# A change to a kernel

A Trainium2 kernel in Tile for eight cores. Each change is traced through the code before it is run; then its result is given, and at the end why.

## The inputs

From the reference program:

~~~python
kernel_name = 'mk_adaln_d1_jaxref_r8_4649f5'
~~~

The reference program's inputs, by name, type and shape, before any split over the cores:

~~~text
L0_attn_x: bfloat16 [4, 512, 256]
L0_attn_attn_norm_w: bfloat16 [256]
L0_attn_ffn_norm_w: bfloat16 [256]
L0_attn_w_qkv: bfloat16 [768, 256]
L0_attn_w_o: bfloat16 [256, 256]
L0_attn_w_up: bfloat16 [1024, 256]
L0_attn_w_down: bfloat16 [256, 512]
L0_ffn_Wg: bfloat16 [704, 256]
L0_ffn_Wu: bfloat16 [704, 256]
L0_ffn_Wd: bfloat16 [256, 704]
L0_ffn_Wr: bfloat16 [8, 256]
L0_ffn_Ag: bfloat16 [8, 16, 256]
L0_ffn_Bg: bfloat16 [8, 704, 16]
L0_ffn_Au: bfloat16 [8, 16, 256]
L0_ffn_Bu: bfloat16 [8, 704, 16]
L0_ffn_Ad: bfloat16 [8, 16, 704]
L0_ffn_Bd: bfloat16 [8, 256, 16]
L0_c: bfloat16 [4, 256]
L0_wmod: bfloat16 [256, 1536]
~~~

## The kernel

This version passes the check below.

~~~python
import ml_dtypes
import numpy as np
from concourse import mybir
from concourse.bass import MemoryType
BF = mybir.dt.bfloat16
F32 = mybir.dt.float32
F16 = mybir.dt.float16
ALU = mybir.AluOpType
ACT = mybir.ActivationFunctionType
AX = mybir.AxisListType
NEG = -1.0e30
EPS = 1e-5
def input_shard_spec():
    return {
        "L0_attn_x": (("core_a", "core_b"), "hbm", None),
        "L0_c": (("core_a", "core_b"), None),
    }
def _consts():
    p = np.arange(128)
    ident = np.eye(128)
    p32 = np.arange(32)
    tri = np.where(p32[None, :] > (p % 32)[:, None], NEG, 0.0)
    i32 = (p32[None, :] == (p % 32)[:, None]) * 1.0
    ones = np.ones((128, 128))
    lm = [np.where(p[None, :] > (p % 32)[:, None] + 32 * ch, NEG, 0.0) for ch in range(4)]
    half = (p // 4) % 2
    inv = 1.0 / 10000.0 ** ((p % 4) * 2 / 8.0)
    ang = inv[:, None] * p[None, :]
    cos = np.cos(ang)
    sin = np.sin(ang) * np.where(half == 1, 1.0, -1.0)[:, None]
    pm = ((p[:, None] // 8) % 4 == np.arange(4)[None, :]).astype(np.float64)
    iota = np.tile(np.repeat(np.arange(8.0), 16), (128, 1))
    bfc = np.concatenate([ident, tri, i32, ones] + lm, 1).astype(ml_dtypes.bfloat16)
    f32c = np.concatenate([cos, sin, pm, iota], 1).astype(np.float32)
    return bfc, f32c
def kernel(tc, ins, outs):
    nc = tc.nc
    V, S, G, T = nc.vector, nc.scalar, nc.gpsimd, nc.tensor
    out = outs[0]
    bfc, f32c = _consts()
    cb_d = nc.inline_tensor(bfc, name="cbf")
    cf_d = nc.inline_tensor(f32c, name="cf32")
    with (
        tc.sbuf_pool(name="w", bufs=1) as W,
        tc.sbuf_pool(name="a", bufs=1) as A,
        tc.sbuf_pool(name="r", bufs=3) as R,
        tc.psum_pool(name="ps", bufs=2) as P,
        nc.allow_non_contiguous_dma(reason="small loads"),
    ):
        def wt(name, shape, dt=BF):
            return W.tile(shape, dt, name=name)
        def at(name, shape, dt=BF):
            return A.tile(shape, dt, name=name)
        def bank(dt=F32):
            return P.tile([128, 512 if dt == F32 else 1024], dt, name="mm", bufs=4)
        def bank2():
            return P.tile([128, 2, 512], F32, name="s", bufs=2)
        D = nc.sync.dma_start
        cT = wt("cT", [128, 2])
        D(out=cT[:], in_=ins["L0_c"][:, :].rearrange("o (k p) -> p (o k)", p=128))
        x_sb = wt("x_sb", [128, 2, 256])
        nc.scalar.dma_start(out=x_sb[:], in_=ins["L0_attn_x"][:, :, :].rearrange("o (b p) d -> p (o b) d", p=128))
        wmod = wt("wmod", [128, 2, 1536])
        wsrc = ins["L0_wmod"][:, :].rearrange("(k p) n -> p k n", p=128)
        D(out=wmod[:, :, 0:512], in_=wsrc[:, :, 0:512])
        cbf = wt("cbf", [128, 832])
        D(out=cbf[:, 0:128], in_=cb_d[:, 0:128])
        nw = wt("nw", [128, 4])
        D(out=nw[:, 0:2], in_=ins["L0_attn_attn_norm_w"][:].rearrange("(k p) -> p k", p=128))
        D(out=nw[:, 2:4], in_=ins["L0_attn_ffn_norm_w"][:].rearrange("(k p) -> p k", p=128))
        def load(name, key, shape, pat, **kw):
            t = wt(name, shape)
            D(out=t[:], in_=ins[key][:, :].rearrange(pat, **kw))
            return t
        qkv_n = load("qkv_n", "L0_attn_w_qkv", [128, 6, 256], "(c p) h -> p c h", p=128)
        cf = wt("cf", [128, 388], F32)
        D(out=cf[:], in_=cf_d[:, :])
        D(out=cbf[:, 128:832], in_=cb_d[:, 128:832])
        D(out=wmod[:, :, 512:1536], in_=wsrc[:, :, 512:1536])
        wo_n = load("wo_n", "L0_attn_w_o", [128, 2, 256], "(c p) h -> p c h", p=128)
        up_n = load("up_n", "L0_attn_w_up", [128, 8, 256], "(c p) h -> p c h", p=128)
        dn_n = load("dn_n", "L0_attn_w_down", [128, 2, 512], "(c p) h -> p c h", p=128)
        wr_n = wt("wr_n", [8, 256])
        D(out=wr_n[:], in_=ins["L0_ffn_Wr"][:, :])
        ag_n = wt("ag_n", [128, 256])
        D(out=ag_n[:], in_=ins["L0_ffn_Ag"][:, :, :].rearrange("e r d -> (e r) d"))
        au_n = wt("au_n", [128, 256])
        D(out=au_n[:], in_=ins["L0_ffn_Au"][:, :, :].rearrange("e r d -> (e r) d"))
        def load704(name, key):
            t = wt(name, [128, 6, 256])
            D(out=t[:, 0:5, :], in_=ins[key][0:640, :].rearrange("(c p) h -> p c h", p=128))
            D(out=t[0:64, 5, :], in_=ins[key][640:704, :])
            return t
        wg_n = load704("wg_n", "L0_ffn_Wg")
        wu_n = load704("wu_n", "L0_ffn_Wu")
        def loadB(name, key):
            t = wt(name, [128, 6, 8, 16])
            for c in range(6):
                n = 128 if c < 5 else 64
                D(out=t[0:n, c], in_=ins[key][:, c * 128:c * 128 + n, :].rearrange("e f r -> f e r"))
            return t
        bg_n = loadB("bg_n", "L0_ffn_Bg")
        bu_n = loadB("bu_n", "L0_ffn_Bu")
        wd_n = load("wd_n", "L0_ffn_Wd", [128, 2, 704], "(c p) h -> p c h", p=128)
        ad_n = wt("ad_n", [128, 704])
        D(out=ad_n[:], in_=ins["L0_ffn_Ad"][:, :, :].rearrange("e r d -> (e r) d"))
        bd_n = wt("bd_n", [128, 2, 8, 16])
        for c in range(2):
            D(out=bd_n[:, c], in_=ins["L0_ffn_Bd"][:, c * 128:c * 128 + 128, :].rearrange("e f r -> f e r"))
        ident, tri, i32, ones = cbf[:, 0:128], cbf[:, 128:160], cbf[:, 160:192], cbf[:, 192:320]
        cosT, sinT, pm, iota = cf[:, 0:128], cf[:, 128:256], cf[:, 256:260], cf[:, 260:388]
        mhalf = wt("mhalf", [128, 1], F32)
        G.memset(mhalf[:], -0.5)
        def rstd(dst, var):
            t = R.tile([128, 1], F32, name="ve")
            V.tensor_scalar(t[:], var, EPS, None, ALU.add)
            G.tensor_tensor(dst, t[:], mhalf[:], ALU.pow)
        def mean_rstd(src, nm):
            st = R.tile([128, 6], F32, name="st")
            V.bn_stats(st[:], src)
            mv = R.tile([128, 2], F32, name="mv" + nm)
            V.bn_aggr(mv[:], st[:])
            rs = R.tile([128, 1], F32, name="rs" + nm)
            rstd(rs[:], mv[:, 1:2])
            return mv, rs
        th = at("th", [128, 2], F32)
        S.activation(th[:], cT[:], ACT.Tanh, scale=0.5)
        sc = at("sc", [128, 2], F32)
        V.tensor_scalar(sc[:], th[:], 1.0, 0.5, ALU.add, ALU.mult)
        V.tensor_tensor(sc[:], sc[:], cT[:], ALU.mult)
        shi = at("shi", [128, 2], F16)
        V.tensor_copy(shi[:], sc[:])
        shb = at("shb", [128, 4, 128], F16)
        for k in range(2):
            V.tensor_copy(shb[:, k], shi[:, k:k + 1].to_broadcast([128, 128]))
        pmod = bank()
        for i in range(2):
            T.matmul(pmod[:], lhsT=shb[:, i], rhs=wmod[:, i, 0:512], start=i == 0, stop=i == 1)
        stats = [mean_rstd(x_sb[:, b], "a") for b in range(2)]
        idh = wt("idh", [128, 128], F16)
        V.tensor_copy(idh[:], ident)
        nwf = wt("nwf", [128, 4], F32)
        G.tensor_copy(nwf[:], nw[:])
        ca1 = at("ca1", [128, 256], F32)
        V.tensor_scalar(ca1[:], pmod[:, 256:512], 1.0, None, ALU.add)
        flip = [0]
        def trans(dst, srcs, mult=None, pt=None):
            n = sum(s.shape[0] for s in srcs)
            k = srcs[0].shape[1]
            if pt is None:
                pt = bank(BF)
            o = 0
            for s in srcs:
                T.transpose(pt[0:k, o:o + s.shape[0]], s, ident[0:s.shape[0], 0:s.shape[0]])
                o += s.shape[0]
            flip[0] ^= 1
            if mult is not None:
                V.tensor_scalar(dst, pt[0:k, 0:n], mult, None, ALU.mult)
            elif flip[0]:
                S.copy(dst, pt[0:k, 0:n])
            else:
                V.tensor_copy(dst, pt[0:k, 0:n])
        qkvT = at("qkvT", [128, 2, 768])
        for kc in range(2):
            trans(qkvT[:, kc], [qkv_n[:, c, kc * 128:kc * 128 + 128] for c in range(6)])
        rotT = at("rotT", [128, 2, 512])
        for kc in range(2):
            a = qkvT[:, kc, 0:512].rearrange("p (h s d) -> p h s d", s=2, d=4)
            r = rotT[:, kc].rearrange("p (h s d) -> p h s d", s=2, d=4)
            for s in range(2):
                G.tensor_copy(r[:, :, s], a[:, :, 1 - s])
        def rms(dst, src):
            jk = R.tile([128, 256], F32, name="jk")
            ss = R.tile([128, 1], F32, name="ss")
            S.activation(jk[:], src, ACT.Square, scale=1.0 / 16, accum_out=ss[:])
            rs = R.tile([128, 1], F32, name="rsq")
            rstd(rs[:], ss[:])
            V.tensor_scalar(dst, src, rs[:], None, ALU.mult)
        def to_feature(dst, ts, src, scale, bias=None):
            pt = bank(F16)
            for kc in range(2):
                T.transpose(pt[:, kc * 128:kc * 128 + 128], src[:, kc * 128:kc * 128 + 128], idh[:])
            if bias is None:
                V.tensor_scalar(dst[:, 0, ts], pt[:, 0:128], scale[:, 0:1], None, ALU.mult)
                S.activation(dst[:, 1, ts], pt[:, 128:256], ACT.Copy, scale=scale[:, 1:2])
            else:
                V.tensor_scalar(dst[:, 0, ts], pt[:, 0:128], scale[:, 0:1], bias[:, 0:1], ALU.mult, ALU.add)
                S.activation(dst[:, 1, ts], pt[:, 128:256], ACT.Identity, scale=scale[:, 1:2], bias=bias[:, 1:2])
        TS = [slice(0, 128), slice(128, 256)]
        h = at("h", [128, 2, 256], F32)
        hT = at("hT", [128, 2, 256], F16)
        for b in range(2):
            mv, rs = stats[b]
            xn = R.tile([128, 256], F32, name="xn")
            V.scalar_tensor_tensor(xn[:], x_sb[:, b], mv[:, 0:1], ca1[:], ALU.subtract, ALU.mult)
            V.scalar_tensor_tensor(h[:, b], xn[:], rs[:], pmod[:, 0:256], ALU.mult, ALU.add)
            hn = R.tile([128, 256], F16, name="hn")
            rms(hn[:], h[:, b])
            to_feature(hT, TS[b], hn, nwf[:, 0:2])
        qkT = at("qkT", [128, 4, 256], F16)
        mqk = at("mqk", [128, 4, 2, 4, 128], F16)
        for c in (2, 0, 3, 1):
            pa = bank()
            for w, o in ((qkvT, 0), (rotT, 256)):
                for kc in range(2):
                    T.matmul(pa[:, o:o + 256], lhsT=w[:, kc, c * 128:c * 128 + 128], rhs=hT[:, kc], start=kc == 0, stop=kc == 1)
            t1 = R.tile([128, 2, 128], F32, name="t1")
            V.tensor_tensor(t1[:], pa[:, 0:256].rearrange("p (b t) -> p b t", b=2), cosT.unsqueeze(1).to_broadcast([128, 2, 128]), ALU.mult)
            t2 = R.tile([128, 2, 128], F32, name="t2")
            V.tensor_tensor(t2[:], pa[:, 256:512].rearrange("p (b t) -> p b t", b=2), sinT.unsqueeze(1).to_broadcast([128, 2, 128]), ALU.mult)
            E = V if c >= 2 else G
            E.tensor_tensor(qkT[:, c], t1[:].rearrange("p b t -> p (b t)"), t2[:].rearrange("p b t -> p (b t)"), ALU.add)
            q3 = qkT[:, c].rearrange("p (b t) -> p b t", b=2)
            for j in range(4):
                if c >= 2 and j < 2:
                    V.tensor_scalar(mqk[:, c, :, j], q3, pm[:, j:j + 1], None, ALU.mult)
                elif j >= 2:
                    S.activation(mqk[:, c, :, j], q3, ACT.Copy, scale=pm[:, j:j + 1])
                else:
                    G.tensor_scalar(mqk[:, c, :, j], q3, pm[:, j:j + 1], None, ALU.mult)
        v9 = at("v9", [128, 2, 32, 9], F16)
        G.memset(v9[:], 1.0)
        for b in range(2):
            pv = bank()
            for kc in range(2):
                T.matmul(pv[:, 0:256], lhsT=hT[:, kc, TS[b]], rhs=qkvT[:, kc, 512:768], start=kc == 0, stop=kc == 1)
            S.copy(v9[:, b, :, 0:8], pv[:, 0:256].rearrange("p (h d) -> p h d", d=8))
        GR = [slice(32 * g, 32 * g + 32) for g in range(4)]
        nm = at("nm", [128, 2, 2, 4, 4])
        dg = at("dg", [128, 2, 8, 4, 32])
        def pass1(dst, b, c, ch):
            n = 32 * ch + 32
            for ps in GR:
                T.matmul(dst[ps], lhsT=qkT[ps, c, b * 128 + 32 * ch:b * 128 + 32 * ch + 32], rhs=mqk[ps, 2 + c, b, :, 0:n], start=True, stop=False, skip_group_check=True)
            d4 = dst.rearrange("p (j k) -> p j k", j=4)
            for ps in GR:
                T.matmul(d4[ps, :, n - 32:n], lhsT=ident[ps, ps], rhs=tri[ps].unsqueeze(1).to_broadcast([32, 4, 32]), start=False, stop=True, skip_group_check=True)
        def rmax(dst, src, k):
            V.tensor_reduce(dst, src.rearrange("p (j k) -> p j k", k=k), AX.X, ALU.max, negate=True)
        def maxima(b):
            for c in range(2):
                xa = bank2()
                pass1(xa[:, 0], b, c, 3)
                rmax(nm[:, b, c, :, 3], xa[:, 0], 128)
                pass1(xa[:, 1, 0:384], b, c, 2)
                pass1(xa[:, 1, 384:512], b, c, 0)
                rmax(nm[:, b, c, :, 2], xa[:, 1, 0:384], 96)
                rmax(nm[:, b, c, :, 0], xa[:, 1, 384:512], 32)
            xb = bank()
            for c in range(2):
                pass1(xb[:, 256 * c:256 * c + 256], b, c, 1)
            V.tensor_reduce(nm[:, b, :, :, 1], xb[:].rearrange("p (c j k) -> p c j k", c=2, k=64), AX.X, ALU.max, negate=True)
            V.tensor_tensor(dg[:, b].rearrange("p a h q -> p (a h) q"), nm[:, b].rearrange("p c j h -> p (c j h)").unsqueeze(2).to_broadcast([128, 32, 32]),
                            i32.unsqueeze(1).to_broadcast([128, 32, 32]), ALU.mult)
        pTs = {}
        def probs(b, c, g2):
            if b not in pTs:
                pTs[b] = A.tile([128, 32, 128], F16, name="pT%d" % b)
            pT = pTs[b]
            s2 = bank2()
            for gi in range(2):
                ps = GR[g2 * 2 + gi]
                T.matmul(s2[:, gi], lhsT=ones[ps], rhs=dg[ps, b, 4 * c:4 * c + 4].rearrange("p j h q -> p (j h q)"), start=True, stop=False, skip_group_check=True)
            for ch in range(4):
                for gi in range(2):
                    ps = GR[g2 * 2 + gi]
                    T.matmul(s2[:, gi].rearrange("p (j h q) -> p j h q", j=4, h=4)[:, :, ch], lhsT=cbf[ps, 320 + 128 * ch:448 + 128 * ch],
                             rhs=i32[ps].unsqueeze(1).to_broadcast([32, 4, 32]), start=False, stop=False, skip_group_check=True)
            for gi in range(2):
                ps = GR[g2 * 2 + gi]
                T.matmul(s2[:, gi], lhsT=qkT[ps, 2 + c, TS[b]], rhs=mqk[ps, c, b], start=False, stop=True, skip_group_check=True)
            h0 = c * 16 + g2 * 8
            S.activation(pT[:, h0:h0 + 8].rearrange("p a k -> p (a k)"), s2[:].rearrange("p a k -> p (a k)"), ACT.Exp, scale=8 ** -0.5)
        ctxT = at("ctxT", [128, 2, 256], F16)
        woT = at("woT", [128, 2, 256])
        upT = at("upT", [128, 2, 1024])
        dnT = at("dnT", [128, 4, 256])
        x2 = at("x2", [128, 2, 256], F32)
        x2T = at("x2T", [128, 2, 256], F16)
        def context(b):
            pT = pTs[b]
            cx = bank()
            for hh in range(32):
                T.matmul(cx[:, hh * 9:hh * 9 + 9], lhsT=pT[:, hh], rhs=v9[:, b, hh], start=True, stop=True)
            cx3 = cx[:, 0:288].rearrange("p (h d) -> p h d", d=9)
            rc = R.tile([128, 32, 1], F32, name="rc")
            V.reciprocal(rc[:], cx3[:, :, 8:9])
            cn = R.tile([128, 256], F16, name="cn")
            V.tensor_tensor(cn[:].rearrange("p (h d) -> p h d", d=8), cx3[:, :, 0:8], rc[:].to_broadcast([128, 32, 8]), ALU.mult)
            pt = bank(F16)
            for kc in range(2):
                T.transpose(pt[:, kc * 128:kc * 128 + 128], cn[:, kc * 128:kc * 128 + 128], idh[:])
            V.tensor_copy(ctxT[:, :, TS[b]], pt[:, 0:256].rearrange("p (k t) -> p k t", k=2))
            po = bank()
            for kc in range(2):
                T.matmul(po[:, 0:256], lhsT=ctxT[:, kc, TS[b]], rhs=woT[:, kc], start=kc == 0, stop=kc == 1)
            V.tensor_tensor(x2[:, b], h[:, b], po[:, 0:256], ALU.add)
            hn = R.tile([128, 256], F16, name="hn")
            rms(hn[:], x2[:, b])
            to_feature(x2T, TS[b], hn, nwf[:, 2:4])
        maxima(0)
        probs(0, 0, 0)
        probs(0, 0, 1)
        maxima(1)
        probs(0, 1, 0)
        probs(0, 1, 1)
        for kc in range(2):
            trans(woT[:, kc], [wo_n[:, c, kc * 128:kc * 128 + 128] for c in range(2)])
        context(0)
        for c in range(2):
            for g2 in range(2):
                probs(1, c, g2)
        context(1)
        V.tensor_tensor(sc[:], sc[:], shi[:], ALU.subtract)
        for k in range(2):
            V.tensor_copy(shb[:, 2 + k], sc[:, k:k + 1].to_broadcast([128, 128]))
        gs = []
        for o in (512, 1280):
            pg = bank()
            for i in range(4):
                T.matmul(pg[:, 0:256], lhsT=shb[:, i], rhs=wmod[:, i % 2, o:o + 256], start=i == 0, stop=i == 3)
            gr = R.tile([128, 256], F32, name="gr")
            S.copy(gr[:], pg[:, 0:256])
            sg = R.tile([128, 256], F32, name="sg")
            G.tensor_scalar(sg[:], gr[:], 0.0, 2.0, ALU.is_ge, ALU.mult)
            G.tensor_scalar(sg[:], sg[:], -1.0, None, ALU.add)
            ab = R.tile([128, 256], F32, name="ab")
            V.scalar_tensor_tensor(ab[:], gr[:], -1.0, gr[:], ALU.mult, ALU.max)
            V.tensor_scalar(ab[:], ab[:], 0.25, None, ALU.max)
            gt = at("gate%d" % o, [128, 256], F32)
            G.tensor_tensor(gt[:], sg[:], ab[:], ALU.mult)
            gs.append(gt)
        ga, gb = gs
        mc = bank()
        for j, n in enumerate((3, 4)):
            for kc in range(2):
                for i in range(2):
                    T.matmul(mc[:, 2 * j + kc:2 * j + kc + 1], lhsT=wmod[:, i, n * 256 + kc * 128:n * 256 + kc * 128 + 128],
                             rhs=shi[:, i:i + 1], start=i == 0, stop=i == 1)
        modc = at("modc", [128, 4], F32)
        V.tensor_copy(modc[:, 0:2], mc[:, 0:2])
        V.tensor_scalar(modc[:, 2:4], mc[:, 2:4], 1.0, None, ALU.add)
        for kc in range(2):
            trans(upT[:, kc], [up_n[:, c, kc * 128:kc * 128 + 128] for c in range(8)])
        trans(dnT[:].rearrange("p a b -> p (a b)"), [dn_n[:, o, f * 128:f * 128 + 128] for f in range(4) for o in range(2)])
        aT = at("aT", [128, 4, 256], F16)
        xg = at("xg", [128, 2, 256], F32)
        x3 = at("x3", [128, 2, 256], F32)
        h2T = at("h2T", [128, 2, 256], F16)
        oh = at("oh", [128, 2, 2, 128])
        ow = at("ow", [128, 2, 2, 128])
        def mlp(b):
            G.tensor_tensor(xg[:, b], x2[:, b], ga[:], ALU.mult)
            G.tensor_tensor(xg[:, b], xg[:, b], x_sb[:, b], ALU.add)
            for f in range(4):
                pg = bank()
                for o, fo in ((0, f), (128, 4 + f)):
                    for kc in range(2):
                        T.matmul(pg[:, o:o + 128], lhsT=upT[:, kc, fo * 128:fo * 128 + 128], rhs=x2T[:, kc, TS[b]], start=kc == 0, stop=kc == 1)
                sg = R.tile([128, 128], F32, name="slu")
                S.activation(sg[:], pg[:, 0:128], ACT.Silu)
                V.scalar_tensor_tensor(aT[:, f, TS[b]], sg[:], 2.0 ** -6, pg[:, 128:256], ALU.mult, ALU.mult)
            pd = bank()
            for f in range(4):
                T.matmul(pd[:, 0:256], lhsT=aT[:, f, TS[b]], rhs=dnT[:, f], start=f == 0, stop=f == 3)
            t = R.tile([128, 256], F32, name="t3")
            V.scalar_tensor_tensor(t[:], pd[:, 0:256], 64.0, ga[:], ALU.mult, ALU.mult)
            V.tensor_tensor(x3[:, b], t[:], xg[:, b], ALU.add)
            mv, rs = mean_rstd(x3[:, b], "b")
            hn = R.tile([128, 256], F16, name="hn")
            V.tensor_scalar(hn[:], x3[:, b], mv[:, 0:1], rs[:], ALU.subtract, ALU.mult)
            to_feature(h2T, TS[b], hn, modc[:, 2:4], modc[:, 0:2])
        zT = at("zT", [128, 2, 2, 128], F16)
        zm = at("zm", [128, 2, 2, 2, 128])
        mw = at("mw", [128, 2, 2, 128])
        def router(b):
            pl = bank()
            for kc in range(2):
                T.matmul(pl[:, 0:8], lhsT=h2T[:, kc, TS[b]], rhs=arT[:, kc, 256:264], start=kc == 0, stop=kc == 1)
            m8 = R.tile([128, 8], F32, name="m8")
            V.max(m8[:], pl[:, 0:8])
            ix = R.tile([128, 8], mybir.dt.uint32, name="ix")
            V.max_index(ix[:], m8[:], pl[:, 0:8])
            ixf = R.tile([128, 8], F32, name="ixf")
            V.tensor_copy(ixf[:], ix[:])
            for k in range(2):
                V.tensor_scalar(oh[:, b, k], iota, ixf[:, k:k + 1], None, ALU.is_equal)
            pz = bank()
            for i in range(2):
                for kc in range(2):
                    T.matmul(pz[:, i * 128:i * 128 + 128], lhsT=arT[:, kc, i * 128:i * 128 + 128], rhs=h2T[:, kc, TS[b]], start=kc == 0, stop=kc == 1)
            S.copy(zT[:, b].rearrange("p a b -> p (a b)"), pz[:, 0:256])
            pm1 = bank()
            for k in range(2):
                T.matmul(pm1[:, k * 128:k * 128 + 128], lhsT=oh[:, b, k], rhs=ident, start=True, stop=True)
            V.tensor_tensor(zm[:, b], pm1[:, 0:256].rearrange("p (k t) -> p k t", k=2).unsqueeze(1).to_broadcast([128, 2, 2, 128]),
                            zT[:, b].unsqueeze(2).to_broadcast([128, 2, 2, 128]), ALU.mult)
            d8 = R.tile([128, 8], F32, name="d8")
            V.tensor_scalar(d8[:], m8[:], m8[:, 0:1], None, ALU.subtract)
            t8 = R.tile([128, 8], F32, name="t8")
            S.activation(t8[:], d8[:], ACT.Tanh, scale=0.5)
            u8 = R.tile([128, 8], F32, name="u8")
            V.tensor_scalar(u8[:], t8[:], -1.0, 1.0, ALU.mult, ALU.add)
            V.reciprocal(u8[:], u8[:])
            e8 = R.tile([128, 8], F32, name="e8")
            V.scalar_tensor_tensor(e8[:], t8[:], 1.0, u8[:], ALU.add, ALU.mult)
            sm = R.tile([128, 1], F32, name="sm")
            V.tensor_reduce(sm[:], e8[:], AX.X, ALU.add)
            V.reciprocal(sm[:], sm[:])
            V.tensor_scalar(e8[:, 0:2], e8[:, 0:2], sm[:], None, ALU.mult)
            for k in range(2):
                V.tensor_scalar(ow[:, b, k], iota, ixf[:, k:k + 1], e8[:, k:k + 1], ALU.is_equal, ALU.mult)
            pm2 = bank()
            for k in range(2):
                T.matmul(pm2[:, k * 128:k * 128 + 128], lhsT=ow[:, b, k], rhs=ident, start=True, stop=True)
            S.copy(mw[:, b].rearrange("p a b -> p (a b)"), pm2[:, 0:256])
        gT = at("gT", [128, 2, 704])
        uT = at("uT", [128, 2, 704])
        arT = at("arT", [128, 2, 264])
        bgT = at("bgT", [128, 704])
        buT = at("buT", [128, 704])
        wdT = at("wdT", [128, 6, 256])
        adT = at("adT", [128, 6, 128])
        bdT = at("bdT", [128, 256])
        mlp(0)
        for kc in range(2):
            ks = slice(kc * 128, kc * 128 + 128)
            trans(arT[:, kc], [ag_n[:, ks], au_n[:, ks], wr_n[:, ks]])
        router(0)
        mlp(1)
        router(1)
        for dst, src in ((gT, wg_n), (uT, wu_n)):
            for kc in range(2):
                trans(dst[:, kc], [src[0:(128 if c < 5 else 64), c, kc * 128:kc * 128 + 128] for c in range(6)])
        for dst, src in ((bgT, bg_n), (buT, bu_n)):
            trans(dst[:], [src[0:(128 if c < 5 else 64), c].rearrange("p e r -> p (e r)") for c in range(6)], mult=2.0)
        trans(adT[:, 0:5].rearrange("p a b -> p (a b)"), [ad_n[:, f * 128:f * 128 + 128] for f in range(5)])
        trans(adT[0:64, 5], [ad_n[:, 640:704]])
        trans(wdT[:, 0:4].rearrange("p a b -> p (a b)"), [wd_n[:, o, f * 128:f * 128 + 128] for f in range(4) for o in range(2)])
        trans(wdT[:, 4], [wd_n[:, o, 512:640] for o in range(2)])
        trans(wdT[0:64, 5], [wd_n[:, o, 640:704] for o in range(2)])
        trans(bdT[:], [bd_n[:, c].rearrange("p e r -> p (e r)") for c in range(2)], mult=2.0)
        hb = at("hb", [128, 2, 6, 128])
        hs = at("hs", [128, 2, 6, 256])
        mine = at("mine", [128, 2, 256])
        every = at("every", [128, 8, 512])
        def moe(b):
            pzd = bank()
            for f in range(6):
                n = 128 if f < 5 else 64
                fs = slice(f * 128, f * 128 + n)
                pk = bank2()
                pb = pk[:, 0]
                for i, w in enumerate((gT, uT)):
                    for kc in range(2):
                        T.matmul(pb[0:n, i * 128:i * 128 + 128], lhsT=w[:, kc, fs], rhs=h2T[:, kc, TS[b]], start=kc == 0, stop=kc == 1)
                sl = [pk[0:n, 1, 256 * i:256 * i + 256] for i in range(2)]
                zr = [zm[:, b, i].rearrange("p k t -> p (k t)") for i in range(2)]
                if n == 128:
                    b16 = R.tile([128, 2, 128], F16, name="b16")
                    S.copy(b16[:].rearrange("p a b -> p (a b)"), pb[:, 0:256])
                for i, (w, lb) in enumerate(((gT, bgT), (uT, buT))):
                    T.matmul(sl[i], lhsT=lb[:, fs], rhs=zr[i], start=True, stop=False)
                    if n == 128:
                        T.matmul(sl[i], lhsT=idh[:], rhs=b16[:, i].unsqueeze(1).to_broadcast([128, 2, 128]), start=False, stop=True)
                    else:
                        for kc in range(2):
                            T.matmul(sl[i], lhsT=w[:, kc, fs], rhs=h2T[:, kc, TS[b]].unsqueeze(1).to_broadcast([128, 2, 128]), start=False, stop=kc == 1)
                sg = R.tile([128, 128], F32, name="slu")
                S.activation(sg[0:n], pb[0:n, 0:128], ACT.Silu)
                V.tensor_tensor(hb[0:n, b, f], sg[0:n], pb[0:n, 128:256], ALU.mult)
                sk = R.tile([128, 256], F32, name="slk")
                S.activation(sk[0:n], pk[0:n, 1, 0:256], ACT.Silu)
                V.tensor_tensor(hs[0:n, b, f], sk[0:n], pk[0:n, 1, 256:512], ALU.mult)
                T.matmul(pzd[:, 0:256], lhsT=adT[0:n, f], rhs=hs[0:n, b, f], start=f == 0, stop=f == 5)
            pf = bank()
            for f in range(6):
                n = 128 if f < 5 else 64
                T.matmul(pf[:, 0:256], lhsT=hb[0:n, b, f], rhs=wdT[0:n, f], start=f == 0, stop=False)
            zd = R.tile([128, 2, 128], BF, name="zd")
            V.tensor_tensor(zd[:].rearrange("p a b -> p (a b)"), pzd[:, 0:256], mw[:, b].rearrange("p a b -> p (a b)"), ALU.mult)
            for k in range(2):
                T.matmul(pf[:, 0:256], lhsT=zd[:, k], rhs=bdT[:], start=False, stop=k == 1)
            t = R.tile([128, 256], F32, name="t3")
            V.tensor_tensor(t[:], pf[:, 0:256], gb[:], ALU.mult)
            V.tensor_tensor(mine[:, b], t[:], x3[:, b], ALU.add)
        for b in range(2):
            moe(b)
        with tc.collective(replica_groups=[list(range(8))], shared_outs=[every[:]], sems=1) as cc:
            (recv,) = cc.sems
            cc.remote_dma_broadcast_einops(every[:], mine[:].rearrange("p a b -> p (a b)"), remote_sem=recv, repeat="R p f -> S p R f")
            cc.wait_inc(recv, 16, acquire=[every[:]])
        nc.sync.dma_start(out=out[:, :, :].rearrange("b (h k p) d -> p (b h) k d", h=2, k=2), in_=every[:].rearrange("p r (k d) -> p r k d", k=2))
~~~

## The check

Each version is built for the chip and then run in the instruction-level simulator with its race detector on. The run must end, and the outputs must be finite and agree with the reference within bounds. A version can fail by a data race, a semaphore race, a deadlock, NaN or inf, wrong values, a read of memory that it has not written, or a refusal by the build. The simulator fills memory that was never written with NaN and refuses most reads of bytes that still belong to an earlier tile. Tile gives a tile its slot at its first write; tiles of one tag take their slots in the order in which the code first writes them, while other ready work may be reordered; a deadlock over slots is found when the kernel is built.

## Change 1, to the kernel above

~~~diff
--- before.py
+++ after.py
@@ -22,6 +22,8 @@
     tri = np.where(p32[None, :] > (p % 32)[:, None], NEG, 0.0)
     i32 = (p32[None, :] == (p % 32)[:, None]) * 1.0
     ones = np.ones((128, 128))
+    perm = np.zeros((128, 128))
+    perm[p ^ 4, p] = 1.0
     lm = [np.where(p[None, :] > (p % 32)[:, None] + 32 * ch, NEG, 0.0) for ch in range(4)]
     half = (p // 4) % 2
     inv = 1.0 / 10000.0 ** ((p % 4) * 2 / 8.0)
@@ -30,7 +32,7 @@
     sin = np.sin(ang) * np.where(half == 1, 1.0, -1.0)[:, None]
     pm = ((p[:, None] // 8) % 4 == np.arange(4)[None, :]).astype(np.float64)
     iota = np.tile(np.repeat(np.arange(8.0), 16), (128, 1))
-    bfc = np.concatenate([ident, tri, i32, ones] + lm, 1).astype(ml_dtypes.bfloat16)
+    bfc = np.concatenate([ident, perm, tri, i32, ones] + lm, 1).astype(ml_dtypes.bfloat16)
     f32c = np.concatenate([cos, sin, pm, iota], 1).astype(np.float32)
     return bfc, f32c
 def kernel(tc, ins, outs):
@@ -52,9 +54,9 @@
         def at(name, shape, dt=BF):
             return A.tile(shape, dt, name=name)
         def bank(dt=F32):
-            return P.tile([128, 512 if dt == F32 else 1024], dt, name="mm", bufs=4)
-        def bank2():
-            return P.tile([128, 2, 512], F32, name="s", bufs=2)
+            return P.tile([128, 512 if dt == F32 else 1024], dt, name="mm", bufs=7)
+        def wbank(dt=F32):
+            return P.tile([128, 512 if dt == F32 else 1024], dt, name="wt", bufs=1)
         D = nc.sync.dma_start
         cT = wt("cT", [128, 2])
         D(out=cT[:], in_=ins["L0_c"][:, :].rearrange("o (k p) -> p (o k)", p=128))
@@ -63,8 +65,8 @@
         wmod = wt("wmod", [128, 2, 1536])
         wsrc = ins["L0_wmod"][:, :].rearrange("(k p) n -> p k n", p=128)
         D(out=wmod[:, :, 0:512], in_=wsrc[:, :, 0:512])
-        cbf = wt("cbf", [128, 832])
-        D(out=cbf[:, 0:128], in_=cb_d[:, 0:128])
+        cbf = wt("cbf", [128, 960])
+        D(out=cbf[:, 0:256], in_=cb_d[:, 0:256])
         nw = wt("nw", [128, 4])
         D(out=nw[:, 0:2], in_=ins["L0_attn_attn_norm_w"][:].rearrange("(k p) -> p k", p=128))
         D(out=nw[:, 2:4], in_=ins["L0_attn_ffn_norm_w"][:].rearrange("(k p) -> p k", p=128))
@@ -75,7 +77,7 @@
         qkv_n = load("qkv_n", "L0_attn_w_qkv", [128, 6, 256], "(c p) h -> p c h", p=128)
         cf = wt("cf", [128, 388], F32)
         D(out=cf[:], in_=cf_d[:, :])
-        D(out=cbf[:, 128:832], in_=cb_d[:, 128:832])
+        D(out=cbf[:, 256:960], in_=cb_d[:, 256:960])
         D(out=wmod[:, :, 512:1536], in_=wsrc[:, :, 512:1536])
         wo_n = load("wo_n", "L0_attn_w_o", [128, 2, 256], "(c p) h -> p c h", p=128)
         up_n = load("up_n", "L0_attn_w_up", [128, 8, 256], "(c p) h -> p c h", p=128)
@@ -107,7 +109,7 @@
         bd_n = wt("bd_n", [128, 2, 8, 16])
         for c in range(2):
             D(out=bd_n[:, c], in_=ins["L0_ffn_Bd"][:, c * 128:c * 128 + 128, :].rearrange("e f r -> f e r"))
-        ident, tri, i32, ones = cbf[:, 0:128], cbf[:, 128:160], cbf[:, 160:192], cbf[:, 192:320]
+        ident, perm, tri, i32, ones = cbf[:, 0:128], cbf[:, 128:256], cbf[:, 256:288], cbf[:, 288:320], cbf[:, 320:448]
         cosT, sinT, pm, iota = cf[:, 0:128], cf[:, 128:256], cf[:, 256:260], cf[:, 260:388]
         mhalf = wt("mhalf", [128, 1], F32)
         G.memset(mhalf[:], -0.5)
@@ -144,11 +146,10 @@
         ca1 = at("ca1", [128, 256], F32)
         V.tensor_scalar(ca1[:], pmod[:, 256:512], 1.0, None, ALU.add)
         flip = [0]
-        def trans(dst, srcs, mult=None, pt=None):
+        def trans(dst, srcs, mult=None):
             n = sum(s.shape[0] for s in srcs)
             k = srcs[0].shape[1]
-            if pt is None:
-                pt = bank(BF)
+            pt = wbank(BF)
             o = 0
             for s in srcs:
                 T.transpose(pt[0:k, o:o + s.shape[0]], s, ident[0:s.shape[0], 0:s.shape[0]])
@@ -160,15 +161,6 @@
                 S.copy(dst, pt[0:k, 0:n])
             else:
                 V.tensor_copy(dst, pt[0:k, 0:n])
-        qkvT = at("qkvT", [128, 2, 768])
-        for kc in range(2):
-            trans(qkvT[:, kc], [qkv_n[:, c, kc * 128:kc * 128 + 128] for c in range(6)])
-        rotT = at("rotT", [128, 2, 512])
-        for kc in range(2):
-            a = qkvT[:, kc, 0:512].rearrange("p (h s d) -> p h s d", s=2, d=4)
-            r = rotT[:, kc].rearrange("p (h s d) -> p h s d", s=2, d=4)
-            for s in range(2):
-                G.tensor_copy(r[:, :, s], a[:, :, 1 - s])
         def rms(dst, src):
             jk = R.tile([128, 256], F32, name="jk")
             ss = R.tile([128, 1], F32, name="ss")
@@ -197,6 +189,20 @@
             hn = R.tile([128, 256], F16, name="hn")
             rms(hn[:], h[:, b])
             to_feature(hT, TS[b], hn, nwf[:, 0:2])
+        qkvT = at("qkvT", [128, 2, 768])
+        rotT = at("rotT", [128, 2, 512])
+        for kc in range(2):
+            ks = slice(kc * 128, kc * 128 + 128)
+            pt = bank(BF)
+            for c in range(6):
+                T.transpose(pt[:, c * 128:c * 128 + 128], qkv_n[:, c, ks], ident)
+            S.copy(qkvT[:, kc], pt[:, 0:768])
+        for kc in range(2):
+            ks = slice(kc * 128, kc * 128 + 128)
+            pr = bank()
+            for c in range(4):
+                T.matmul(pr[:, c * 128:c * 128 + 128], lhsT=qkv_n[:, c, ks], rhs=perm, start=True, stop=True)
+            S.copy(rotT[:, kc], pr[:])
         qkT = at("qkT", [128, 4, 256], F16)
         mqk = at("mqk", [128, 4, 2, 4, 128], F16)
         for c in (2, 0, 3, 1):
@@ -212,12 +218,10 @@
             E.tensor_tensor(qkT[:, c], t1[:].rearrange("p b t -> p (b t)"), t2[:].rearrange("p b t -> p (b t)"), ALU.add)
             q3 = qkT[:, c].rearrange("p (b t) -> p b t", b=2)
             for j in range(4):
-                if c >= 2 and j < 2:
+                if c >= 2:
                     V.tensor_scalar(mqk[:, c, :, j], q3, pm[:, j:j + 1], None, ALU.mult)
-                elif j >= 2:
+                else:
                     S.activation(mqk[:, c, :, j], q3, ACT.Copy, scale=pm[:, j:j + 1])
-                else:
-                    G.tensor_scalar(mqk[:, c, :, j], q3, pm[:, j:j + 1], None, ALU.mult)
         v9 = at("v9", [128, 2, 32, 9], F16)
         G.memset(v9[:], 1.0)
         for b in range(2):
@@ -237,40 +241,36 @@
                 T.matmul(d4[ps, :, n - 32:n], lhsT=ident[ps, ps], rhs=tri[ps].unsqueeze(1).to_broadcast([32, 4, 32]), start=False, stop=True, skip_group_check=True)
         def rmax(dst, src, k):
             V.tensor_reduce(dst, src.rearrange("p (j k) -> p j k", k=k), AX.X, ALU.max, negate=True)
-        def maxima(b):
-            for c in range(2):
-                xa = bank2()
-                pass1(xa[:, 0], b, c, 3)
-                rmax(nm[:, b, c, :, 3], xa[:, 0], 128)
-                pass1(xa[:, 1, 0:384], b, c, 2)
-                pass1(xa[:, 1, 384:512], b, c, 0)
-                rmax(nm[:, b, c, :, 2], xa[:, 1, 0:384], 96)
-                rmax(nm[:, b, c, :, 0], xa[:, 1, 384:512], 32)
-            xb = bank()
-            for c in range(2):
-                pass1(xb[:, 256 * c:256 * c + 256], b, c, 1)
-            V.tensor_reduce(nm[:, b, :, :, 1], xb[:].rearrange("p (c j k) -> p c j k", c=2, k=64), AX.X, ALU.max, negate=True)
-            V.tensor_tensor(dg[:, b].rearrange("p a h q -> p (a h) q"), nm[:, b].rearrange("p c j h -> p (c j h)").unsqueeze(2).to_broadcast([128, 32, 32]),
-                            i32.unsqueeze(1).to_broadcast([128, 32, 32]), ALU.mult)
-        pTs = {}
-        def probs(b, c, g2):
-            if b not in pTs:
-                pTs[b] = A.tile([128, 32, 128], F16, name="pT%d" % b)
+        def maxima(b, c):
+            for chs in ((3,), (2, 0), (1,)):
+                xa = bank()
+                o = 0
+                for ch in chs:
+                    n = 128 * ch + 128
+                    pass1(xa[:, o:o + n], b, c, ch)
+                    o += n
+                o = 0
+                for ch in chs:
+                    n = 128 * ch + 128
+                    rmax(nm[:, b, c, :, ch], xa[:, o:o + n], n // 4)
+                    o += n
+            V.tensor_tensor(dg[:, b, 4 * c:4 * c + 4].rearrange("p a h q -> p (a h) q"), nm[:, b, c].rearrange("p j h -> p (j h)").unsqueeze(2).to_broadcast([128, 16, 32]),
+                            i32.unsqueeze(1).to_broadcast([128, 16, 32]), ALU.mult)
+        pTs = [A.tile([128, 32, 128], F16, name="pT%d" % b) for b in range(2)]
+        def probs(b, c):
             pT = pTs[b]
-            s2 = bank2()
-            for gi in range(2):
-                ps = GR[g2 * 2 + gi]
-                T.matmul(s2[:, gi], lhsT=ones[ps], rhs=dg[ps, b, 4 * c:4 * c + 4].rearrange("p j h q -> p (j h q)"), start=True, stop=False, skip_group_check=True)
+            s2 = [bank() for g in range(4)]
+            for g, ps in enumerate(GR):
+                T.matmul(s2[g][:], lhsT=ones[ps], rhs=dg[ps, b, 4 * c:4 * c + 4].rearrange("p j h q -> p (j h q)"), start=True, stop=False, skip_group_check=True)
             for ch in range(4):
-                for gi in range(2):
-                    ps = GR[g2 * 2 + gi]
-                    T.matmul(s2[:, gi].rearrange("p (j h q) -> p j h q", j=4, h=4)[:, :, ch], lhsT=cbf[ps, 320 + 128 * ch:448 + 128 * ch],
+                for g, ps in enumerate(GR):
+                    T.matmul(s2[g][:].rearrange("p (j h q) -> p j h q", j=4, h=4)[:, :, ch], lhsT=cbf[ps, 448 + 128 * ch:576 + 128 * ch],
                              rhs=i32[ps].unsqueeze(1).to_broadcast([32, 4, 32]), start=False, stop=False, skip_group_check=True)
-            for gi in range(2):
-                ps = GR[g2 * 2 + gi]
-                T.matmul(s2[:, gi], lhsT=qkT[ps, 2 + c, TS[b]], rhs=mqk[ps, c, b], start=False, stop=True, skip_group_check=True)
-            h0 = c * 16 + g2 * 8
-            S.activation(pT[:, h0:h0 + 8].rearrange("p a k -> p (a k)"), s2[:].rearrange("p a k -> p (a k)"), ACT.Exp, scale=8 ** -0.5)
+            for g, ps in enumerate(GR):
+                T.matmul(s2[g][:], lhsT=qkT[ps, 2 + c, TS[b]], rhs=mqk[ps, c, b], start=False, stop=True, skip_group_check=True)
+            for g in range(4):
+                h0 = c * 16 + g * 4
+                S.activation(pT[:, h0:h0 + 4].rearrange("p a k -> p (a k)"), s2[g][:], ACT.Exp, scale=8 ** -0.5)
         ctxT = at("ctxT", [128, 2, 256], F16)
         woT = at("woT", [128, 2, 256])
         upT = at("upT", [128, 2, 1024])
@@ -298,25 +298,24 @@
             hn = R.tile([128, 256], F16, name="hn")
             rms(hn[:], x2[:, b])
             to_feature(x2T, TS[b], hn, nwf[:, 2:4])
-        maxima(0)
-        probs(0, 0, 0)
-        probs(0, 0, 1)
-        maxima(1)
-        probs(0, 1, 0)
-        probs(0, 1, 1)
+        maxima(0, 0)
+        maxima(0, 1)
+        probs(0, 0)
+        maxima(1, 0)
+        probs(0, 1)
+        maxima(1, 1)
+        probs(1, 0)
+        context(0)
+        probs(1, 1)
+        context(1)
         for kc in range(2):
             trans(woT[:, kc], [wo_n[:, c, kc * 128:kc * 128 + 128] for c in range(2)])
-        context(0)
-        for c in range(2):
-            for g2 in range(2):
-                probs(1, c, g2)
-        context(1)
         V.tensor_tensor(sc[:], sc[:], shi[:], ALU.subtract)
         for k in range(2):
             V.tensor_copy(shb[:, 2 + k], sc[:, k:k + 1].to_broadcast([128, 128]))
         gs = []
         for o in (512, 1280):
-            pg = bank()
+            pg = wbank()
             for i in range(4):
                 T.matmul(pg[:, 0:256], lhsT=shb[:, i], rhs=wmod[:, i % 2, o:o + 256], start=i == 0, stop=i == 3)
             gr = R.tile([128, 256], F32, name="gr")
@@ -331,7 +330,7 @@
             G.tensor_tensor(gt[:], sg[:], ab[:], ALU.mult)
             gs.append(gt)
         ga, gb = gs
-        mc = bank()
+        mc = wbank()
         for j, n in enumerate((3, 4)):
             for kc in range(2):
                 for i in range(2):
@@ -422,13 +421,9 @@
         wdT = at("wdT", [128, 6, 256])
         adT = at("adT", [128, 6, 128])
         bdT = at("bdT", [128, 256])
-        mlp(0)
         for kc in range(2):
             ks = slice(kc * 128, kc * 128 + 128)
             trans(arT[:, kc], [ag_n[:, ks], au_n[:, ks], wr_n[:, ks]])
-        router(0)
-        mlp(1)
-        router(1)
         for dst, src in ((gT, wg_n), (uT, wu_n)):
             for kc in range(2):
                 trans(dst[:, kc], [src[0:(128 if c < 5 else 64), c, kc * 128:kc * 128 + 128] for c in range(6)])
@@ -440,6 +435,10 @@
         trans(wdT[:, 4], [wd_n[:, o, 512:640] for o in range(2)])
         trans(wdT[0:64, 5], [wd_n[:, o, 640:704] for o in range(2)])
         trans(bdT[:], [bd_n[:, c].rearrange("p e r -> p (e r)") for c in range(2)], mult=2.0)
+        mlp(0)
+        router(0)
+        mlp(1)
+        router(1)
         hb = at("hb", [128, 2, 6, 128])
         hs = at("hs", [128, 2, 6, 256])
         mine = at("mine", [128, 2, 256])
@@ -449,12 +448,12 @@
             for f in range(6):
                 n = 128 if f < 5 else 64
                 fs = slice(f * 128, f * 128 + n)
-                pk = bank2()
-                pb = pk[:, 0]
+                pb = bank()
+                pk = bank()
                 for i, w in enumerate((gT, uT)):
                     for kc in range(2):
                         T.matmul(pb[0:n, i * 128:i * 128 + 128], lhsT=w[:, kc, fs], rhs=h2T[:, kc, TS[b]], start=kc == 0, stop=kc == 1)
-                sl = [pk[0:n, 1, 256 * i:256 * i + 256] for i in range(2)]
+                sl = [pk[0:n, 256 * i:256 * i + 256] for i in range(2)]
                 zr = [zm[:, b, i].rearrange("p k t -> p (k t)") for i in range(2)]
                 if n == 128:
                     b16 = R.tile([128, 2, 128], F16, name="b16")
@@ -470,8 +469,8 @@
                 S.activation(sg[0:n], pb[0:n, 0:128], ACT.Silu)
                 V.tensor_tensor(hb[0:n, b, f], sg[0:n], pb[0:n, 128:256], ALU.mult)
                 sk = R.tile([128, 256], F32, name="slk")
-                S.activation(sk[0:n], pk[0:n, 1, 0:256], ACT.Silu)
-                V.tensor_tensor(hs[0:n, b, f], sk[0:n], pk[0:n, 1, 256:512], ALU.mult)
+                S.activation(sk[0:n], pk[0:n, 0:256], ACT.Silu)
+                V.tensor_tensor(hs[0:n, b, f], sk[0:n], pk[0:n, 256:512], ALU.mult)
                 T.matmul(pzd[:, 0:256], lhsT=adT[0:n, f], rhs=hs[0:n, b, f], start=f == 0, stop=f == 5)
             pf = bank()
             for f in range(6):
~~~

### Trace

1. Hunks in order.
 - `_consts`: adds `perm` [128,128] after `ident`; `cbf` grows from 832 to 960 columns.
 - Pools: tag `mm` goes from 4 to 7 bufs, tag `s` is dropped, and tag `wt` arrives with 1 buf.
 - The `cbf` loads split at 256 and the slice names shift.
 - `trans` takes its bank from `wbank(BF)`; the `pt` argument goes.
 - `qkvT`/`rotT` building moves after the `h` loop; `rotT` now comes from matmuls with `perm`.
 - The `mqk` engines change: V for c>=2, S otherwise.
 - `maxima(b, c)` uses one-bank tiles and `dg` is written by half.
 - `probs(b, c)` holds four `mm` banks; the `pTs` tiles are created up front.
 - The schedule of `maxima`/`probs`/`context` changes around the `woT` loop.
 - `pg` and `mc` move to `wt`; `mlp`/`router` follow all weight transposes; `moe` uses two `mm` banks instead of one `s` tile.

2. Constants. Offsets: ident 0:128, perm 128:256, tri 256:288, i32 288:320, ones 320:448, lm from 448. The last lm slice is 448+384 = 832 to 960. The loads write 0:256 and 256:960, so every column is written before use. In SBUF `cbf` adds 256 bytes per partition, a small growth.

3. PSUM space. 7 × 2 KiB + 1 × 2 KiB = 16 KiB per partition, which is exactly the 8 banks of 2 KiB that the Trainium skill gives in its PSUM page. A BF16 bank is 1024 × 2 = 2048 bytes, so the mixed dtypes of a tag have one size. It fits.

4. `rotT`. `T.matmul(pr[...], lhsT=qkv_n[:, c, ks], rhs=perm)` gives out[m, p] = sum over k of qkv_n[k, m]·perm[k, p]. With `perm[p ^ 4, p] = 1.0` that is qkv_n[p^4, m]. The old copies swapped the two 4-wide halves of each group of 8, which is the same p^4. Four c blocks of 128 fill 512 fp32, one bank. Each is a start/stop group on disjoint columns, and nothing accumulates later, so a cleared bit costs nothing. Values agree.

5. `qkvT`. Six transposes write 768 BF16 columns, 1536 bytes of a bank, and `S.copy` takes all 768. `hT` and `qkvT` both precede the `c` loop. Order holds.

6. `mqk`. For c=2,3 all four j are written by V; for c=0,1 all four by S, with `pm[:, j:j + 1]` an fp32 [128,1] operand. Every slice keeps a writer.

7. `maxima`. For (3,): n = 512, k = 128. For (2, 0): 384 then 128, offsets 0 and 384, k = 96 and 32. For (1,): 256, k = 64. Is the second `pass1` in the shared bank harmful through its clear? Its `start=True` matmul clears bits of the whole bank in its quadrant, but the ch=2 group has already issued its `stop=True` matmul, and data stays. Columns are disjoint and reads come after. All four ch columns of `nm[:, b, c]` are filled before `dg`, whose half `4 * c:4 * c + 4` has 4×4 = 16 rows of 32, matching `[128, 16, 32]`.

8. `probs`. Four `bank()` tiles are live, one per quadrant row tile, so each row group writes its own bank. The mask slice `448 + 128 * ch` agrees with step 2. The Exp writes h0 = 16c + 4g, 4 heads each: c=1, g=3 gives 28:32. All 32 heads are written. With 7 slots and first writes in order, a fifth-tile request waits only on earlier readers, which depend on nothing later.

9. `context`. Among its reads: `pT`, `v9`, `h`, and `rhs=woT[:, kc]` in the `po` matmul. Who writes `woT` before then? The only writer is `trans(woT[:, kc], [wo_n[...] ...])`. Reading the new order off the hunk: `maxima(0, 0)`, `maxima(0, 1)`, `probs(0, 0)`, `maxima(1, 0)`, `probs(0, 1)`, `maxima(1, 1)`, `probs(1, 0)`, `context(0)`, `probs(1, 1)`, `context(1)`, and only then `for kc in range(2): trans(woT...)`. In the old text that loop stood before `context(0)`; the removed `context(0)` and `context(1)` lines followed it.

10. Could scheduling move the transposes ahead of the read? Dependencies come from the access history in the order the code writes the instructions. At `context(0)` the history of `woT` is empty, so the `po` matmul gets no edge from a writer; the later `trans` copy instead must follow that read as a write after a read. Could an earlier tile supply the data? `woT = at("woT", [128, 2, 256])` only names a tile; it is a single-use tag in pool `A`, and no memset touches it. Nothing loads it by DMA: the DMA fills `wo_n`, not `woT`. Concretely, for b=0, kc=0, the matmul reads 128 × 256 BF16 values of `woT` with no write behind them. That happens on every schedule; at run time these bytes would be NaN fill, and the tile does not even have a slot, which comes at a first write.

11. Remaining places. `pg` and `mc` on `wt`: one slot, each evacuated (`S.copy`, `V` writes to `modc`) before the next first write, so they serialise without a cycle. `mlp`/`router`: `arT` is written before `router(0)`, and `upT`, `dnT` earlier. `zm`, `mw`, `bgT`, `bdT` all precede `moe`.

12. `moe` slots: `pzd` is held through six f trips, with `pb` and `pk` rotating in the other slots of 7. By f=3 the tile order reaches the slot after `pk` of f=2; any freed slot serves, since earlier `pb`/`pk` are released after their Silu and multiply. `pk[0:n, 256:512]` is in range. `pzd` is alone in its bank, so no other group's clear reaches its accumulation.

13. Weighing. The renumbering, `perm`, bank counts and `moe` rewrite all hold. The one fault is `woT` being consumed in `context(0)` and `context(1)` above its only writer. It is certain, and it is met as a read of a tile not yet written, before any NaN could be carried to an output. The forecast is a failure by a read of unwritten memory.

Verdict before the run: it reads memory that it has not written, or goes out of bounds (chance of passing: 2 in 100).

### Result

The version read memory that it had not written, or went out of bounds.

~~~text
concourse.bass_interp.WorkerFailure: Worker process crashed during simulation: 1 (exit code 1), 2 (exit code 1), 3 (exit code 1), 4 (exit code 1), 5 (exit code 1), 6 (exit code 1), 7 (exit code 1), 8 (exit code 1)
Worker 1 raised RuntimeError: Attempt to read data for sbuf tensor woT_338 (id: 74) accessed memory that's uninitialized
(The other workers' errors are in this exception's `raised`, and on stderr.)
~~~

## Trying a fix

Step 9 of the trace found this fault. The message's `woT_338 (id: 74)` is the tile `woT`, which the `po` matmul in `context(0)` takes as `rhs=woT[:, kc]` before its only writer; 1 is the worker's number. The patch puts that loop back above `context(0)`.

~~~diff
--- before.py
+++ after.py
@@ -306,9 +306,9 @@
         maxima(1, 1)
         probs(1, 0)
+        for kc in range(2):
+            trans(woT[:, kc], [wo_n[:, c, kc * 128:kc * 128 + 128] for c in range(2)])
         context(0)
         probs(1, 1)
         context(1)
-        for kc in range(2):
-            trans(woT[:, kc], [wo_n[:, c, kc * 128:kc * 128 + 128] for c in range(2)])
         V.tensor_tensor(sc[:], sc[:], shi[:], ALU.subtract)
         for k in range(2):
~~~

Both halves of `woT` are now written before either `context` call reads them, so each `po` matmul gets an edge from the copies. The transposes use the single `wt` slot, which nothing in `context` or `probs` holds, so no cycle over slots arises. No tile is added, and PSUM stays at 8 banks. The remaining risk is a later fault that the crash hid, in the seven `mm` slots or in `moe`; the recount shows none. Chance of passing: 93 in 100.

The patched version passed the check.

The run confirms that `woT` was the only fault the check meets, in the simulator; the patched version was not run on a chip. The patch cures it: both copies now precede the `po` reads in code order. It gives up only the change's placing of that loop after both `context` calls. By the same rule, any place between the creation of `woT` and `context(0)` would order these reads, such as before `maxima(0, 0)`. The other hunks passed together, none tested alone.

## Why change 1 failed

Tile derives its edges from the access history in code order, so a read placed above its writer gets no edge from it. That rule belongs to Tile; the initialization check is the simulator's. The starting kernel was protected because the `woT` loop stood ahead of `context(0)`.

A chip would be harmed (not run): the matmul would use whatever bytes lay there as attention output weights, and nothing in the kernel would make `x2` right.

The trace in hindsight. The forecast was right, and by the real cause. Step 9 decided it, and step 10 closed the escape through reordering.

One side remark is false. Step 10, "the tile does not even have a slot": the message reports a read of an "sbuf tensor", so the simulated read had an address.

The failing version was built and reached the simulator, so the build found no deadlock over slots, which agrees with steps 11 and 12. Its run stopped at `woT` and settles nothing else about them; the patched version's pass, with the same `bank`, `wbank` and `moe` lines, supports them in the simulator.

To carry over. When a change moves code that writes a tile, or a call that reads one, list that tile's writes and reads in code order, looking inside the helper functions, and see that each read comes after the writes of all its bytes; Tile adds no edge from a write that the code places after the read.
